# A change to a kernel

A Trainium2 kernel in raw Bass. Each change is traced through the code before it is run; then its result is given, and at the end why.

## The inputs

From the reference program:

~~~python
kernel_name = 'mk_adj_resnorm_d1_adj_r2_e5d22d'
_drawn_inputs = setup_inputs
def setup_inputs(seed: int=0):
    np.random.seed(seed)
    _w = jnp.asarray
    def _rec_inputs():
        import jax
        import jax.numpy as jnp
        _gk = jax.random.key(seed)
        x = 0.0002141 + 1 * jax.random.normal(jax.random.fold_in(_gk, 1), (128, 64, 384), jnp.float32)
        _a = jax.random.bernoulli(jax.random.fold_in(_gk, 2), 0.125, (128, 64, 64))
        _a = jnp.logical_or(_a, jnp.swapaxes(_a, -1, -2))
        _a = jnp.logical_or(_a, jnp.eye(64, dtype=bool))
        adj = _a.astype(jnp.int32)
        return (x, adj)
    x, adj = _rec_inputs()
    def _L0_gnn_setup():
        import jax, jax.numpy as jnp
        import numpy as np
        B, S, HID, DEP, DS, NTYPES = (8, 128, 384, 64, 384, 45)
        NEG = -1000000000.0
        key = jax.random.key(seed)
        ks = jax.random.split(key, 10)
        sc = lambda fan_in: 1.0 / np.sqrt(fan_in)
        return {'h': jax.random.normal(ks[0], (B, S, HID), dtype=jnp.float32), 'dep_type_matrix': jax.random.randint(ks[1], (B, S, S), 0, NTYPES), 'dep_emb_table': jax.random.normal(ks[2], (NTYPES, DEP), dtype=jnp.float32), 'W1_w': jax.random.normal(ks[3], (HID + DEP, DS), dtype=jnp.float32) * sc(HID + DEP), 'W1_b': jnp.zeros((DS,), dtype=jnp.float32), 'W2_w': jax.random.normal(ks[4], (HID + DEP, DS), dtype=jnp.float32) * sc(HID + DEP), 'W2_b': jnp.zeros((DS,), dtype=jnp.float32), 'gcn_w': jax.random.normal(ks[5], (HID, HID), dtype=jnp.float32) * sc(HID), 'gcn_b': jnp.zeros((HID,), dtype=jnp.float32), 'Wo_w': jax.random.normal(ks[6], (DS, HID), dtype=jnp.float32) * sc(DS), 'Wo_b': jnp.zeros((HID,), dtype=jnp.float32)}
    _L0_gnn_all = _L0_gnn_setup()
    _L0_gnn_in = {k: v for k, v in _L0_gnn_all.items() if k in ('dep_emb_table', 'W1_w', 'W1_b', 'W2_w', 'W2_b', 'gcn_w', 'gcn_b', 'Wo_w', 'Wo_b')}
    del _L0_gnn_all
    return {'x': x, 'adj': adj, 'L0_gnn_dep_emb_table': _L0_gnn_in['dep_emb_table'], 'L0_gnn_W1_w': _L0_gnn_in['W1_w'], 'L0_gnn_W1_b': _L0_gnn_in['W1_b'], 'L0_gnn_W2_w': _L0_gnn_in['W2_w'], 'L0_gnn_W2_b': _L0_gnn_in['W2_b'], 'L0_gnn_gcn_w': _L0_gnn_in['gcn_w'], 'L0_gnn_gcn_b': _L0_gnn_in['gcn_b'], 'L0_gnn_Wo_w': _L0_gnn_in['Wo_w'], 'L0_gnn_Wo_b': _L0_gnn_in['Wo_b']}
def setup_inputs(seed=0):
    import zlib
    import numpy as np
    out = dict(_drawn_inputs(seed))
    spreads = {'L0_gnn_W1_b': (0.0, 0.1),
     'L0_gnn_W2_b': (0.0, 0.1),
     'L0_gnn_gcn_b': (0.0, 0.1),
     'L0_gnn_Wo_b': (0.0, 0.1)}
    factors = {}
    for name, (base, spread) in spreads.items():
        noise = np.random.default_rng([zlib.crc32(name.encode()), seed]).standard_normal(out[name].shape)
        drawn = base * np.exp(spread * noise) if base else spread * noise
        out[name] = jnp.asarray(drawn.astype(out[name].dtype))
    for name, factor in factors.items():
        out[name] = (out[name] * factor).astype(out[name].dtype)
    return out
~~~

## The kernel

This version passes the check below. Parts that the changes do not touch are left out, as marked.

~~~python
from contextlib import ExitStack
import concourse.bass as bass
from concourse import mybir
F32 = mybir.dt.float32
F32R = mybir.dt.float32r
I32 = mybir.dt.int32
ALU = mybir.AluOpType
ACT = mybir.ActivationFunctionType
AX_X = mybir.AxisListType.X
AX_XY = mybir.AxisListType.XY
P = 128
SQUARE = 32
NEG = 1.0e9
EPS = 1e-5
WARM_UP = 384, 384, 192
SHARE = 256
def gnn_layernorm_kernel(nc, x, x_t, adj, adj_t, edge, biases, w1_t, w2_t, gcn_w, wo_w, wo_b, out):
    HID, TOKENS = x_t.shape
    NODES = adj.shape[2]
    EDIM, NTYPES = edge.shape[0], edge.shape[1] - 2 * HID
    C = HID // P
    PAIRS = 4
    GT = PAIRS * P
    GROUPS = TOKENS // GT
    HALVES = PAIRS // 2
    MIX = PAIRS * NODES
    LAST = GROUPS - 1
# ... lines 28 to 37 left out
    with ExitStack() as ctx:
        def sb(name, shape, dt=F32):
            return ctx.enter_context(nc.sbuf_tensor(name, shape, dt))
        def sem(name):
            return ctx.enter_context(nc.semaphore(name))
# ... lines 43 to 55 left out
        ident = sb("ident", [P, P])
# ... lines 57 to 79 left out
        u_row = sb("u_row", [P, HID])
        xu_row = sb("xu_row", [P, PAIRS])
        srow = sb("srow", [P, PAIRS])
        rel = sb("rel", [P, PAIRS, NODES])
        nmax = sb("nmax", [P, PAIRS])
        prob = sb("prob", [P, PAIRS, NODES])
        psum_row = sb("psum_row", [P, PAIRS])
        rsum = sb("rsum", [P, PAIRS])
        attn = sb("attn", [P, C, P])
        weights = sb("weights", [P, PAIRS, NODES])
        at_sb = sb("at_sb", [P, MIX])
        hs_sb = sb("hs_sb", [P, C, P])
        y_sb = sb("y_sb", [P, 2, PAIRS, HID])
        stats = sb("stats", [P, PAIRS, 6])
        mv = sb("mv", [P, 3 * PAIRS, 2])
        veps = sb("veps", [P, 3 * PAIRS])
        mhalf = sb("mhalf", [P, 3 * PAIRS])
        eps_sb = sb("eps_sb", [P, 3 * PAIRS])
        rstd = sb("rstd", [P, 3 * PAIRS])
        nmr = sb("nmr", [P, 3 * PAIRS])
        nmean = sb("nmean", [P, 1])
        adj_max = sb("adj_max", [P, PAIRS, NODES], I32)
        row_max = sb("row_max", [P, 1])
        all_max = sb("all_max", [1, 1])
        general = sb("general", [1, 1], I32)
        kinds = sb("kinds", [P, NTYPES], I32)
        ones = sb("ones", [P, 1])
        zero = sb("zero", [P, 1])
        c1_all = sb("c1_all", [P, C, NTYPES])
        c2_all = sb("c2_all", [P, C, NTYPES])
        c12_all = sb("c12_all", [P, C, NTYPES])
        u_all = sb("u_all", [P, C, NTYPES])
        r_all = sb("r_all", [P, C, NTYPES])
        k_all = sb("k_all", [P, NTYPES])
        xu_sb = sb("xu_sb", [P, NTYPES])
        xr_sb = sb("xr_sb", [P, NTYPES])
        onehot = sb("onehot", [P, NODES, NTYPES])
        pick_u = sb("pick_u", [P, NODES])
        pick_r = sb("pick_r", [P, P])
        edges = sb("edges", [P, NODES])
        u_sb = sb("u_sb", [P, C])
        u_diag = onehot[:].rearrange("p m t -> p (m t)")[:, PAIRS * HID:(PAIRS + 1) * HID]
        products = onehot[:].rearrange("p m t -> p (m t)")[:, 0:PAIRS * HID].rearrange("p (q d) -> p q d", d=HID)
        banks = ctx.enter_context(nc.psum_tensor("banks", [P, 8, 512], F32))
        bank = [banks[:, i, :] for i in range(8)]
        score = bank[0]
        SCORE0_BANK = bank[0], bank[7]
        GEMM_BANK = [bank[2], bank[3], bank[1]]
        PROJ_BANK = bank[4:7]
        PROJ1_BANK = bank[1:4]
        M_BANK = bank[4:7]
        U_BANK = bank[7]
        C_BANK = bank[3]
        C_WIDTH = 32
        WARM_BANK = bank[3]
        MIX_BANK = ((4, 4, 6), (5, 5, 7))
        BLOCKS = 0, 2, 1
        K_AT = C * NODES
# ... lines 138 to 186 left out
        negm = sem("negm")
        xb = sem("xb")
        proj_mm = sem("proj_mm")
        gt_ready = sem("gt_ready")
# ... lines 191 to 198 left out
        expd = sem("expd")
        normed = sem("normed")
        turned = sem("turned")
        at_ready = sem("at_ready")
        mix_begun = sem("mix_begun")
        mix_mm = sem("mix_mm")
        zhi = sem("zhi")
        zlo = sem("zlo")
        hshi = sem("hshi")
        less_ready = sem("less_ready")
        hslo = sem("hslo")
        out_mm = sem("out_mm")
        added = sem("added")
        statd = sem("statd")
        aggrd = sem("aggrd")
        veps_ready = sem("veps_ready")
        rstd_ready = sem("rstd_ready")
        y_ready = sem("y_ready")
        nmr_ready = sem("nmr_ready")
        y_end = sem("y_end")
        veps_end = sem("veps_end")
        nmean_ready = sem("nmean_ready")
        centred = sem("centred")
        tail_ready = sem("tail_ready")
        kinds_ready = sem("kinds_ready")
        zero_ready = sem("zero_ready")
        c_all_mm = sem("c_all_mm")
        c_all_ready = sem("c_all_ready")
        c12_ready = sem("c12_ready")
        tables_mm = sem("tables_mm")
        tables_ready = sem("tables_ready")
        pair_xt_loaded = sem("pair_xt_loaded")
        pair_x_loaded = sem("pair_x_loaded")
        pair_adj_loaded = sem("pair_adj_loaded")
        pair_x_mm = sem("pair_x_mm")
        pair_x_ready = sem("pair_x_ready")
        pair_pick = sem("pair_pick")
        pair_score_mm = sem("pair_score_mm")
        pair_rel = sem("pair_rel")
        pair_exp = sem("pair_exp")
        pair_rsum = sem("pair_rsum")
        pair_attn = sem("pair_attn")
        pair_turn_mm = sem("pair_turn_mm")
# ... lines 242 to 251 left out
        def is_general(eng):
            eng.wait_ge(general_ready, 1)
            return eng.value_load(general[0:1, 0:1], min_val=0, max_val=1) > 0
        def f32(ap):
            return ap.bitcast(F32)
        def out_bank(g, q):
            if static(g, LAST - 2) and HALVES <= q:
                return bank[(3, 2)[q - HALVES]]
            if static(g, LAST - 1):
                return bank[(3, 1, 6, 7)[q]]
            if static(g, LAST):
                return bank[(3, 1, 2, 4)[q]]
            return bank[(1, 2, 3, 1)[q]]
        def gemm_bank(g):
            return [bank[2], bank[4], bank[5]] if static(g, LAST) else GEMM_BANK
        def column(g, q):
            return q + PAIRS * max(g - (LAST - 2), 0) if isinstance(g, int) else q
        def y_home(g, slot):
            if static(g, LAST):
                return xt_sb[:, 0].rearrange("p c t -> p (c t)").rearrange("p (q d) -> p q d", d=HID)
            return y_sb[:, slot]
        def hs_home(g):
            return (xt_hi[:, 0], xt_lo[:, 0]) if static(g, LAST - 1) else (hs_hi, hs_lo)
        def mixed(f):
            at, b0, b1 = MIX * (f % 2), MIX_BANK[0][f], MIX_BANK[1][f]
            halves = banks[:, b0:b1 + 1, at:at + MIX]
            return halves.rearrange("p h (q n) -> p h q n", n=NODES)
        def by_graph(row):
            return row.rearrange("p (q h n) -> p h q n", h=2, n=NODES)
        def run(eng, body):
            body(0, 0)
            body(1, 1)
            with eng.Fori(0, (GROUPS - 4) // 2) as i:
                body(2 * i + 2, 0)
                body(2 * i + 3, 1)
            body(LAST - 1, 0)
            body(LAST, 1)
        def static(g, n):
            return isinstance(g, int) and g == n
        def before(g, n):
            return not isinstance(g, int) or g < n
        def half(g, slot):
            return g // 2 if isinstance(g, int) else (g - slot) // 2
        STORES = [HALVES * (GROUPS // 2), HALVES * (GROUPS // 2 - 1) + PAIRS + 1]
        block = ctx.enter_context(nc.Block())
        @block.sync
        def _(sp):
            def load_adj(g, slot):
                for e in range(2):
                    sp.dma_start(adj_sb[e * NODES:(e + 1) * NODES, slot], adj_rows[g][e]).then_inc(adj_loaded[slot], 16)
# ... lines 302 to 319 left out
            def body(g, par):
# ... lines 321 to 330 left out
                elif static(g, LAST - 1):
                    sp.wait_ge(score_mm, g + 1)
                    sp.wait_ge(xlo, g + 1)
                    sp.dma_start(y_home(LAST, 1), x_rows[LAST]).then_inc(y_last_loaded, 16)
                if static(g, 0) or static(g, 1):
                    return
# ... lines 337 to 350 left out
            for q in range(PAIRS - 1):
                sp.wait_ge(y_end, q + 5)
                sp.dma_start(out_rows[LAST][:, q], y_home(LAST, 1)[:, q]).then_inc(stored[1], 16)
            sp.wait_ge(y_ready, HALVES * (LAST - 2) + 1)
            sp.dma_start(out_rows[LAST][:, PAIRS - 1, 0:SHARE], y_home(LAST, 1)[:, PAIRS - 1, 0:SHARE]).then_inc(stored[1], 16)
            again = is_general(sp)
            for slot in range(2):
# ... lines 358 to 370 left out
        def _(pe):
            def three(acc, a_hi, a_lo, b_hi, b_lo, first, last):
                pe.matmul(acc, a_hi, b_hi, start=first, stop=False)
                pe.matmul(acc, a_hi, b_lo, start=False, stop=False)
                return pe.matmul(acc, a_lo, b_hi, start=False, stop=last)
            def proj(g, par, into=PROJ_BANK, parts=range(C * C)):
                for part in parts:
                    f, c = part // C, part % C
                    fs = slice(f * P, (f + 1) * P)
                    mm = three(into[f][:, 0:GT], m_hi[:, c, fs], m_lo[:, c, fs],
                               xt_hi[:, par, c, :], xt_lo[:, par, c, :], c == 0, c == C - 1)
                    if c == C - 1:
                        mm.then_inc(proj_mm, 1)
# ... lines 384 to 398 left out
            def gemm(g):
                for f in range(C):
                    fs = slice(f * P, (f + 1) * P)
                    if static(g, LAST):
                        pe.wait_ge(added, PAIRS * (g - 1))
                    elif not (static(g, 0) or static(g, LAST - 1) and f == C - 1):
                        pe.wait_ge(added, PAIRS * (g - 1) + f + 2)
                    for n, c in enumerate(BLOCKS):
# ... lines 407 to 411 left out
            def mix(g, par):
                pe.wait_ge(at_ready, g + 1)
                if static(g, 0):
                    pe.wait_ge(gt_ready, C)
                elif not static(g, LAST):
                    pe.wait_ge(gt_ready, C * (g + 2))
                pe.sem_inc(mix_begun, 1)
                def pass_of(*streams):
                    for q in range(PAIRS):
                        for f, h in streams:
                            at = MIX * (f % 2)
                            rows = slice(h * NODES, (h + 1) * NODES)
                            for e in range(2):
                                mm = pe.matmul(
                                    bank[MIX_BANK[h][f]][e * NODES:(e + 1) * NODES, at + q * NODES:at + (q + 1) * NODES],
                                    x_sb[rows, par, q, f * P + e * NODES:f * P + (e + 1) * NODES],
                                    at_sb[rows, q * NODES:(q + 1) * NODES], start=True, stop=True)
                    return mm
                pass_of((0, 1), (0, 0))
                pass_of((1, 1), (1, 0)).then_inc(mix_part, 1)
                pass_of((2, 1), (2, 0)).then_inc(mix_mm, 1)
            def out(g, q):
                if q < HALVES or static(g, LAST):
                    pe.wait_ge(hslo, C * (g + 1))
                if static(g, LAST) and q < HALVES:
                    pe.wait_ge(added, PAIRS * (g - 1) + q + 1)
                elif q == PAIRS - 1 and static(g, LAST - 2):
                    pe.wait_ge(hslo, C * (g + 1) + 1)
                elif q == PAIRS - 1 and before(g, LAST - 2):
                    pe.wait_ge(added, PAIRS * g + 1)
                ts = slice(q * P, (q + 1) * P)
                high, low = hs_home(g)
                for n, c in enumerate(BLOCKS):
                    mm = three(out_bank(g, q)[:, 0:HID], high[:, c, ts], low[:, c, ts], wo_hi[:, c, :], wo_lo[:, c, :],
                               n == 0, n == C - 1)
                mm.then_inc(out_mm, 1)
            def warm(n):
                pe.matmul(WARM_BANK[:, 0:n], zero[:].to_broadcast([P, P]), zero[:].to_broadcast([P, n]),
                          start=True, stop=True)
            pe.wait_ge(warm_zero, 1)
            for n in WARM_UP:
                warm(n)
            def m_stage(c):
                pe.wait_ge(w12_loaded[c], 32)
                for d in range(C):
                    mm = pe.matmul(M_BANK[d][:, 0:HID + 1], w1t_sb[:, c, d * P:(d + 1) * P], w2t_sb[:, c, :],
                                   start=(c == 0), stop=(c == C - 1))
                    if c == C - 1:
                        mm.then_inc(m_mm, 1)
            def r_stage(d):
                for c in range(C):
                    for e in range(2):
                        at = d * P + e * NODES
                        pe.matmul(score[e * NODES:(e + 1) * NODES, d * NODES:(d + 1) * NODES],
                                  w2t_sb[:, c, at:at + NODES], c1_sb[:, c:c + 1].to_broadcast([P, NODES]),
                                  start=(c == 0), stop=(c == C - 1))
            pe.wait_ge(zero_column, 1)
# ... lines 469 to 473 left out
            for c in range(C):
                mm = pe.matmul(C_BANK[:, 2 * c * C_WIDTH:2 * (c + 1) * C_WIDTH], edge_sb[:, NTYPES + c * P:NTYPES + (c + 1) * P],
                               pair, start=True, stop=True)
            mm.then_inc(c_mm, 1)
            pe.wait_ge(c2_ready, 2)
            for d in range(C):
                for e in range(2):
                    at = d * P + e * NODES
                    pe.matmul(M_BANK[d][e * NODES:(e + 1) * NODES, HID:HID + 1], w1t_sb[:, 0, at:at + NODES],
                              c2_sb[:, 0:1], start=False, stop=False)
            m_stage(1)
            m_stage(2)
# ... lines 486 to 490 left out
            pe.matmul(score[:, K_AT:K_AT + C], ones[:].to_broadcast([P, P]), c12_sb[:],
                      start=True, stop=True).then_inc(rk_mm, 1)
            pe.wait_ge(m_lo_ready, C)
            pe.wait_ge(u_sb_ready, 1)
# ... lines 495 to 497 left out
            pe.wait_ge(u_diag_ready, 1)
            pe.matmul(U_BANK[:, 0:HID], ones[:].to_broadcast([P, P]), u_diag, start=True, stop=True).then_inc(u_mm, 1)
            proj(0, 0, PROJ_BANK, range(C, C * C))
            pe.wait_ge(xlo, 2)
# ... lines 502 to 530 left out
            pe.wait_ge(rowmax_ready, 1)
            pe.wait_ge(at_ready, GROUPS)
            pe.transpose(score[0:1, 0:P], row_max[:], ident[:]).then_inc(rowmax_mm, 1)
            with pe.If(is_general(pe)):
                for slot in range(2):
# ... lines 536 to 553 left out
                with pe.Fori(0, TOKENS // P) as n:
# ... lines 555 to 570 left out
                    pe.wait_ge(pair_pick, 6 * n + 3)
                    pe.matmul(score[:, 0:P], pick_r[:], ident[:], start=False, stop=True).then_inc(pair_score_mm, 1)
                    pe.wait_ge(pair_attn, n + 1)
                    pe.transpose(score[:, P:2 * P], attn[:, 0, :], ident[:]).then_inc(pair_turn_mm, 1)
                    pe.wait_ge(pair_at_ready, n + 1)
                    for f in range(C):
# ... lines 577 to 585 left out
        def _(act):
# ... lines 587 to 591 left out
            def split_x(g, slot):
                act.wait_ge(xt_loaded[slot], 16 * (half(g, slot) + 1))
                act.copy(xt_hi[:, slot], xt_sb[:, slot]).then_inc(xhi, 1)
            def project_out(g, of=PROJ_BANK, parts=range(C)):
                for f in parts:
                    act.wait_ge(proj_mm, C * g + f + 1)
                    act.activation(gt_sb[:, f, :], of[f][:, 0:GT], ACT.Identity,
                                   bias=r_sb[:, f:f + 1]).then_inc(gt_ready, 1)
            def row_terms(g):
                act.wait_ge(xu_ready, g + 1)
                act.activation(srow[:], xu_row[:], ACT.Identity, bias=k_sb[:, 0:1]).then_inc(srow_ready, 1)
            def normalise_last(g, slot, n, pairs):
                act.wait_ge(nmr_ready, n)
                for q in pairs:
                    at = column(g, q)
                    a = act.activation(y_home(g, slot)[:, q, :], y_home(g, slot)[:, q, :], ACT.Identity,
                                       bias=nmr[:, at:at + 1], scale=rstd[:, at:at + 1])
                a.then_inc(y_end, 1)
            act.wait_ge(xt0_loaded, 16)
            for c in range(C):
                act.copy(xt_hi[:, 0, c, 0:GT // 2], xt_sb[:, 0, c, 0:GT // 2]).then_inc(xt0_hi, 1)
            act.wait_ge(xt_loaded[0], 16)
            act.copy(xt_hi[:, 0, :, GT // 2:GT], xt_sb[:, 0, :, GT // 2:GT]).then_inc(xhi, 1)
            for d in range(C):
                act.wait_ge(m_mm, d + 1)
                act.copy(m_hi[:, d, :], M_BANK[d][:, 0:HID]).then_inc(m_hi_ready, 1)
            split_x(1, 1)
            act.wait_ge(gcn_loaded, 16)
            act.copy(gcn_hi[:], gcn_sb[:]).then_inc(gcn_hi_ready, 1)
            act.wait_ge(rk_ready, 2)
            project_out(0)
            row_terms(0)
            act.wait_ge(wo_loaded, 16)
            act.copy(wo_hi[:], wo_sb[:]).then_inc(wo_hi_ready, 1)
            def weigh(g):
                if static(g, 0):
                    act.wait_ge(masked_half, 3)
                else:
                    act.wait_ge(masked, 3 * (g + 1))
                for q in range(PAIRS):
                    if static(g, 0) and q == HALVES:
                        act.wait_ge(masked, 3)
                    a = act.activation(prob[:, q, :], rel[:, q, :], ACT.Exp, bias=nmax[:, q:q + 1],
                                       accum_out=psum_row[:, q:q + 1])
                a.then_inc(expd, 1)
            def split_z(g):
                act.wait_ge(mix_part, g + 1)
                for n, f in enumerate(BLOCKS):
                    if n == 1:
                        act.wait_ge(mix_mm, g + 1)
                    elif n == C - 1:
                        act.wait_ge(zlo, C * g + 1)
                    act.copy(by_graph(z_hi[:, f, :]), mixed(f)).then_inc(zhi, 1)
            def hidden(g):
                if static(g, 0):
                    act.wait_ge(ngb_ready, 1)
                else:
                    act.wait_ge(hslo, C * g)
                for f in range(C):
                    act.wait_ge(gemm_mm, C * g + f + 1)
                    act.activation(hs_home(g)[0][:, f, :], gemm_bank(g)[f][:, 0:GT], ACT.Relu,
                                   bias=gb_sb[:, f:f + 1]).then_inc(hshi, 1)
                    act.wait_ge(hshi, C * g + f + 1)
                    act.activation(less_sb[:, f, :], f32(hs_home(g)[0][:, f, :]), ACT.Identity,
                                   bias=ngb_sb[:, f:f + 1]).then_inc(less_ready, 1)
            def body(g, par):
                if static(g, 0):
                    weigh(g)
                    project_out(1, PROJ1_BANK)
                    return
                split_z(g - 1)
                if static(g, 1):
                    row_terms(g)
                    split_x(g + 1, 1 - par)
                weigh(g)
                hidden(g - 1)
                if before(g, LAST - 1):
                    split_x(g + 2, par)
                if before(g, LAST):
                    project_out(g + 1)
                    row_terms(g + 1)
                else:
                    split_z(g)
                    normalise_last(LAST - 2, 1, 1, (0, 1))
                    normalise_last(LAST - 2, 1, 1, (2, 3))
                    hidden(g)
            run(act, body)
            normalise_last(LAST - 1, 0, 2, (0, 1))
            normalise_last(LAST - 1, 0, 3, (2, 3))
            for q in range(PAIRS - 1):
                normalise_last(LAST, 1, q + 4, (q,))
            end, at = y_home(LAST, 1)[:, PAIRS - 1, SHARE:HID], column(LAST, PAIRS - 1)
            act.wait_ge(nmean_ready, 1)
            act.activation(end, end, ACT.Identity, bias=nmean[:, 0:1]).then_inc(centred, 1)
            act.wait_ge(rstd_ready, LAST + 5)
            act.wait_ge(centred, 1)
            act.activation(end, end, ACT.Identity, bias=zero[:, 0:1], scale=rstd[:, at:at + 1]).then_inc(tail_ready, 1)
            act.wait_ge(tail_ready, 1)
            act.dma_start(out_rows[LAST][:, PAIRS - 1, SHARE:HID], end).then_inc(stored[1], 16)
            with act.If(is_general(act)):
                with act.Fori(0, TOKENS // P) as n:
                    act.wait_ge(pair_rel, 5 * (n + 1))
                    act.activation(prob[:, 0, :], rel[:, 0, :], ACT.Exp, bias=nmax[:, 0:1],
                                   accum_out=psum_row[:, 0:1]).then_inc(pair_exp, 1)
                    act.wait_ge(pair_turn_mm, n + 1)
                    act.copy(at_sb[:, 0:P], score[:, P:2 * P]).then_inc(pair_at_ready, 1)
                    act.wait_ge(pair_mix_mm, n + 1)
                    for f in range(C):
                        a = act.activation(hs_sb[:, f, 0:P], bank[5][:, f * P:(f + 1) * P], ACT.Relu,
                                           bias=gb_sb[:, f:f + 1])
                    a.then_inc(pair_hs_ready, 1)
        @block.vector
        def _(dve):
            def row_products(g, slot):
                dve.wait_ge(x_loaded[slot], 16 * (half(g, slot) + 1))
                if not static(g, 0):
                    dve.wait_ge(srow_ready, g)
                for q in range(PAIRS):
                    a = dve.scalar_tensor_tensor(products[:, q, :], x_sb[:, slot, q, :], 1.0, u_row[:], ALU.mult, ALU.mult,
                                                 accum_out=xu_row[:, q:q + 1])
                a.then_inc(xu_ready, 1)
            def add_x(g, slot, q):
                if q == 0:
                    dve.wait_ge(xb, g + 1)
                dve.wait_ge(out_mm, PAIRS * g + q + 1)
                dve.tensor_tensor(y_home(g, slot)[:, q, :], out_bank(g, q)[:, 0:HID], y_home(g, slot)[:, q, :],
                                  ALU.add).then_inc(added, 1)
            def statistics(g, slot, q):
                dve.wait_ge(added, PAIRS * g + q + 1)
                dve.bn_stats(stats[:, q, :], y_home(g, slot)[:, q, :]).then_inc(statd, 1)
            def residual(g, slot, q):
                add_x(g, slot, q)
                statistics(g, slot, q)
            def moments(g, pairs):
                for q in pairs:
                    a = dve.bn_aggr(mv[:, column(g, q), :], stats[:, q, :])
                a.then_inc(aggrd, 1)
            def normalise(g, slot, n, pairs):
                dve.wait_ge(rstd_ready, n)
                for q in pairs:
                    at = column(g, q)
                    a = dve.tensor_scalar(y_home(g, slot)[:, q, :], y_home(g, slot)[:, q, :], mv[:, at, 0:1], rstd[:, at:at + 1],
                                          ALU.subtract, ALU.mult)
                a.then_inc(y_ready, 1)
            dve.memset(zero[:], 0.0).then_inc(warm_zero, 1)
# ... lines 737 to 756 left out
            for c in range(C):
                dve.wait_ge(xt0_hi, c + 1)
                dve.tensor_tensor(xt_lo[:, 0, c, 0:GT // 2], xt_sb[:, 0, c, 0:GT // 2],
                                  f32(xt_hi[:, 0, c, 0:GT // 2]), ALU.subtract).then_inc(xt0_lo, 1)
            for d in range(C):
                dve.wait_ge(m_hi_ready, d + 1)
                dve.tensor_tensor(m_lo[:, d, :], M_BANK[d][:, 0:HID], f32(m_hi[:, d, :]),
                                  ALU.subtract).then_inc(m_lo_ready, 1)
            dve.tensor_copy(u_sb[:], banks[:, 4:7, HID]).then_inc(u_sb_ready, 1)
            dve.wait_ge(ident_ready, 1)
            dve.wait_ge(u_sb_ready, 1)
            for d in range(C):
                a = dve.tensor_scalar(u_diag[:, d * P:(d + 1) * P], ident[:], u_sb[:, d:d + 1], None, ALU.mult)
            a.then_inc(u_diag_ready, 1)
            dve.wait_ge(rk_mm, 1)
            dve.tensor_copy(r_sb[:], score[:, 0:K_AT:NODES]).then_inc(rk_ready, 1)
            dve.tensor_reduce(k_sb[:], score[:, K_AT:K_AT + C], AX_X, ALU.add).then_inc(rk_ready, 1)
            dve.wait_ge(u_mm, 1)
            dve.tensor_copy(u_row[:], U_BANK[:, 0:HID]).then_inc(u_ready, 1)
            dve.wait_ge(u_ready, 1)
            row_products(0, 0)
            dve.wait_ge(gcn_hi_ready, 1)
            dve.tensor_tensor(gcn_lo[:], gcn_sb[:], f32(gcn_hi[:]), ALU.subtract).then_inc(gcn_lo_ready, 1)
            def most(slot):
                dve.tensor_tensor(adj_max[:], adj_max[:], adj_sb[:, slot], ALU.max).then_inc(adjmax, 1)
            def low_z(g):
                for n, f in enumerate(BLOCKS):
                    dve.wait_ge(zhi, C * g + n + 1)
                    for h in range(HALVES):
                        a = dve.tensor_tensor(by_graph(z_lo[:, f, :])[:, h], mixed(f)[:, h],
                                              by_graph(f32(z_hi[:, f, :]))[:, h], ALU.subtract)
                    a.then_inc(zlo, 1)
            def low_hidden(g, f):
                dve.wait_ge(less_ready, C * g + f + 1)
                dve.scalar_tensor_tensor(hs_home(g)[1][:, f, :], gemm_bank(g)[f][:, 0:GT], ngb_sb[:, f:f + 1],
                                         less_sb[:, f, :], ALU.max, ALU.subtract).then_inc(hslo, 1)
            def turn(g):
                dve.wait_ge(normed, 2 * (g + 1))
                dve.transpose(at_sb[:], weights[:].rearrange("p q n -> p (q n)")).then_inc(turned, 1)
                if static(g, LAST):
                    low_hidden(g - 1, 0)
                dve.wait_ge(turned, g + 1)
                crossed = at_sb[:].rearrange("p (q n) -> p q n", n=NODES)
                for to, of in ((1, 0), (0, 1), (3, 2), (2, 3)):
                    i, j = of % 2 * SQUARE, to % 2 * SQUARE
                    a = dve.transpose(crossed[to * SQUARE:(to + 1) * SQUARE, :, i:i + SQUARE],
                                      weights[of * SQUARE:(of + 1) * SQUARE, :, j:j + SQUARE])
                a.then_inc(at_ready, 1)
            def mask_scores(pairs, into, slot, done, count):
                qs = slice(pairs.start, pairs.stop)
                for q in pairs:
                    a = dve.scalar_tensor_tensor(rel[:, q, :], into[:, q * NODES:(q + 1) * NODES],
                                                 srow[:, q:q + 1], adj_sb[:, slot, q, :], ALU.add, ALU.mult)
                a.then_inc(done, 1)
                dve.wait_ge(done, count + 1)
                dve.tensor_tensor(rel[:, qs], rel[:, qs], neg_sb[:, slot, qs], ALU.add).then_inc(done, 1)
                dve.wait_ge(done, count + 2)
                dve.tensor_reduce(nmax[:, qs], rel[:, qs], AX_X, ALU.max, negate=True).then_inc(done, 1)
            def body(g, par):
                if not static(g, 0):
                    low_z(g - 1)
                dve.wait_ge(score_half if static(g, 0) else score_mm, g + 1)
# ... lines 819 to 826 left out
                if not (static(g, 0) or static(g, 1) or static(g, LAST)):
                    dve.wait_ge(statd, PAIRS * (g - 1))
                if static(g, 0):
                    dve.wait_ge(max_zero, 1)
                else:
                    dve.wait_ge(adjmax, g)
                most(par)
                if not (static(g, 0) or static(g, 1) or static(g, LAST)):
                    moments(g - 2, range(PAIRS))
                dve.wait_ge(expd, g + 1)
                dve.reciprocal(rsum[:], psum_row[:]).then_inc(normed, 1)
# ... lines 838 to 844 left out
                if before(g, LAST):
                    row_products(g + 1, 1 - par)
                if not (static(g, 0) or static(g, 1) or static(g, LAST)):
                    for h in range(HALVES):
                        normalise(g - 2, par, g - 1, (2 * h, 2 * h + 1))
                if not (static(g, 0) or static(g, 1)):
                    for f in range(1 if static(g, LAST) else 0, C):
                        low_hidden(g - 1, f)
                if before(g, LAST):
                    if not static(g, 0):
                        for q in range(PAIRS - 1 if static(g, LAST - 1) else PAIRS):
                            residual(g - 1, 1 - par, q)
                    return
                residual(g - 2, par, 3)
                dve.wait_ge(statd, PAIRS * (g - 1))
                moments(g - 2, range(PAIRS))
                low_z(g)
                residual(g - 1, 1 - par, 0)
                residual(g - 1, 1 - par, 1)
                dve.wait_ge(statd, PAIRS * (g - 1) + 2)
                moments(g - 1, (0, 1))
                dve.wait_ge(adjmax, GROUPS)
                dve.tensor_reduce(row_max[:], adj_max[:], AX_XY, ALU.max).then_inc(rowmax_ready, 1)
                for f in range(C):
                    low_hidden(g, f)
                residual(g - 1, 1 - par, 2)
                residual(g - 1, 1 - par, 3)
                dve.wait_ge(statd, PAIRS * g)
                moments(g - 1, (2, 3))
            run(dve, body)
            for q in range(PAIRS):
                residual(LAST, 1, q)
                dve.wait_ge(statd, PAIRS * LAST + q + 1)
                moments(LAST, (q,))
            end, at = y_home(LAST, 1)[:, PAIRS - 1, :], column(LAST, PAIRS - 1)
            dve.wait_ge(aggrd, LAST + 5)
            dve.tensor_scalar(veps[:, at:at + 1], mv[:, at, 1:2], EPS, None, ALU.add).then_inc(veps_end, 1)
            dve.tensor_scalar(nmean[:], mv[:, at, 0:1], -1.0, None, ALU.mult).then_inc(nmean_ready, 1)
            dve.wait_ge(rowmax_mm, 1)
            dve.tensor_reduce(all_max[:], score[0:1, 0:P], AX_X, ALU.max).then_inc(allmax_ready, 1)
            dve.wait_ge(allmax_ready, 1)
            dve.tensor_scalar(general[:], all_max[:], 1.0, None, ALU.is_gt).then_inc(general_ready, 1)
            dve.wait_ge(rstd_ready, LAST + 5)
            dve.tensor_scalar(end[:, 0:SHARE], end[:, 0:SHARE], mv[:, at, 0:1], rstd[:, at:at + 1],
                              ALU.subtract, ALU.mult).then_inc(y_ready, 1)
            with dve.If(is_general(dve)):
                dve.memset(ones[:], 1.0)
                dve.memset(pick_r[:], 0.0).then_inc(zero_ready, 1)
                dve.wait_ge(c_all_mm, 1)
                for n, (c_all, b_sb) in enumerate(((c1_all, b1_sb), (c2_all, b2_sb))):
                    for c in range(C):
                        a = dve.tensor_scalar(c_all[:, c, :], bank[1 + n][:, c * NTYPES:(c + 1) * NTYPES],
                                              b_sb[:, c:c + 1], None, ALU.add)
                a.then_inc(c_all_ready, 1)
                dve.wait_ge(c_all_ready, 1)
                dve.tensor_tensor(c12_all[:], c1_all[:], c2_all[:], ALU.mult).then_inc(c12_ready, 1)
                dve.wait_ge(tables_mm, 1)
                for c in range(C):
                    dve.tensor_copy(u_all[:, c, :], bank[3][:, c * NTYPES:(c + 1) * NTYPES])
                    dve.tensor_copy(r_all[:, c, :], bank[4][:, c * NTYPES:(c + 1) * NTYPES])
                dve.tensor_copy(k_all[:], bank[5][:, 0:NTYPES]).then_inc(tables_ready, 1)
                dve.wait_ge(tables_ready, 1)
                dve.wait_ge(zero_ready, 1)
                dve.wait_ge(kinds_ready, 1)
                def spread(row):
                    return row.rearrange("p (o t) -> p o t", o=1).to_broadcast([P, NODES, NTYPES])
                with dve.Fori(0, TOKENS // P) as n:
# ... lines 912 to 918 left out
                    for side, row in ((1, xr_sb), (0, xu_sb)):
                        done = 6 * n + (0 if side else 3)
                        if not side:
                            dve.wait_ge(pair_pick, done)
                        dve.tensor_tensor(onehot[:], adj_sb[:, side, 0, :].rearrange("p (m o) -> p m o", o=1)
# ... lines 924 to 948 left out
                    dve.wait_ge(pair_rel, 5 * n + 4)
                    dve.tensor_reduce(nmax[:, 0:1], rel[:, 0, :], AX_X, ALU.max, negate=True).then_inc(pair_rel, 1)
                    dve.wait_ge(pair_exp, n + 1)
                    dve.reciprocal(rsum[:, 0:1], psum_row[:, 0:1]).then_inc(pair_rsum, 1)
# ... lines 953 to 964 left out
                    dve.wait_ge(pair_y, 3 * n + 2)
                    dve.bn_stats(stats[:, 0, :], y_sb[:, 0, 0, :]).then_inc(pair_y, 1)
                    dve.wait_ge(pair_y, 3 * (n + 1))
                    dve.tensor_copy(stats[:, 1, :], stats[:, 0, :])
                    dve.bn_aggr(mv[:, 0, :], stats[:, 0, :]).then_inc(pair_aggr, 1)
                    dve.wait_ge(pair_rstd, n + 1)
                    dve.tensor_scalar(y_sb[:, 0, 0, :], y_sb[:, 0, 0, :], mv[:, 0, 0:1], rstd[:, 0:1],
                                      ALU.subtract, ALU.mult).then_inc(pair_y_ready, 1)
        @block.gpsimd
        def _(pool):
            def split_x(g, slot):
                pool.wait_ge(xhi, g + 1)
                pool.tensor_tensor(xt_lo[:, slot], xt_sb[:, slot], f32(xt_hi[:, slot]),
                                   ALU.subtract).then_inc(xlo, 1)
            def mask(g, slot):
                pool.tensor_scalar(neg_sb[:, slot], adj_sb[:, slot], NEG, -NEG, ALU.mult, ALU.add).then_inc(negm, 1)
            def bias_x(g, slot):
                if static(g, LAST):
                    pool.wait_ge(y_last_loaded, 16)
                else:
                    pool.wait_ge(y_loaded[slot], 16 * (half(g, slot) + 1))
                pool.tensor_tensor(y_home(g, slot), y_home(g, slot),
                                   wob_sb[:].rearrange("p (o n) -> p o n", o=1).to_broadcast([P, PAIRS, HID]),
                                   ALU.add).then_inc(xb, 1)
            def inverse_std(n, g, qs):
                qs = slice(column(g, qs.start), column(g, qs.start) + qs.stop - qs.start)
                pool.wait_ge(aggrd, n)
                pool.tensor_tensor(veps[:, qs], mv[:, qs, 1], eps_sb[:, qs], ALU.add).then_inc(veps_ready, 1)
                pool.wait_ge(veps_ready, n)
                pool.tensor_tensor(rstd[:, qs], veps[:, qs], mhalf[:, qs], ALU.pow).then_inc(rstd_ready, 1)
            def shift(n, g, pairs):
                pool.wait_ge(rstd_ready, n)
                for q in pairs:
                    at = column(g, q)
                    a = pool.tensor_scalar(nmr[:, at:at + 1], mv[:, at, 0:1], rstd[:, at:at + 1], -1.0, ALU.mult, ALU.mult)
                a.then_inc(nmr_ready, 1)
            pool.memset(mhalf[:], -0.5)
            pool.memset(eps_sb[:], EPS)
            pool.iota(kinds[:], pattern=[[1, NTYPES]], base=0, channel_multiplier=0).then_inc(kinds_ready, 1)
            pool.memset(ident[:], 0.0).then_inc(ident_zero, 1)
            pool.wait_ge(ident_zero, 1)
            pool.affine_select(out=ident[:], in_=ident[:], compare_op=ALU.not_equal, fill=1.0, base=0,
                               pattern=[[-1, P]], channel_multiplier=1).then_inc(ident_ready, 1)
            pool.wait_ge(xhi, 1)
            pool.tensor_tensor(xt_lo[:, 0, :, GT // 2:GT], xt_sb[:, 0, :, GT // 2:GT],
                               f32(xt_hi[:, 0, :, GT // 2:GT]), ALU.subtract).then_inc(xlo, 1)
            split_x(1, 1)
            pool.wait_ge(adj_loaded[0], 32)
            mask(0, 0)
            pool.wait_ge(wob_loaded, 16)
            def body(g, par):
                if not (static(g, 0) or static(g, 1) or static(g, LAST)):
                    inverse_std(g - 1, g - 2, slice(0, PAIRS))
                pool.wait_ge(normed, 2 * (g + 1))
                if before(g, LAST):
                    pool.wait_ge(adj_loaded[1 - par], 32 * (half(g + 1, 1 - par) + 1))
                if static(g, 1):
                    pool.wait_ge(wo_hi_ready, 1)
                    pool.tensor_tensor(wo_lo[:], wo_sb[:], f32(wo_hi[:]), ALU.subtract).then_inc(wo_lo_ready, 1)
                    pool.wait_ge(xu_ready, g + 2)
                elif not (static(g, 0) or static(g, LAST)):
                    pool.wait_ge(y_ready, HALVES * (g - 1))
                if not static(g, 0):
                    bias_x(g - 1, 1 - par)
                if static(g, LAST):
                    bias_x(g, par)
                    inverse_std(g - 1, g - 2, slice(0, PAIRS))
                    shift(g - 1, g - 2, range(PAIRS))
                    for h in range(HALVES):
                        inverse_std(g + h, g - 1, slice(2 * h, 2 * h + 2))
                        shift(g + h, g - 1, (2 * h, 2 * h + 1))
                    return
                mask(g + 1, 1 - par)
                if before(g, LAST - 1):
                    split_x(g + 2, par)
            run(pool, body)
            for q in range(PAIRS - 1):
                inverse_std(LAST + 2 + q, LAST, slice(q, q + 1))
                shift(LAST + 2 + q, LAST, (q,))
            end = slice(column(LAST, PAIRS - 1), column(LAST, PAIRS - 1) + 1)
            pool.wait_ge(veps_end, 1)
            pool.tensor_tensor(rstd[:, end], veps[:, end], mhalf[:, end], ALU.pow).then_inc(rstd_ready, 1)
            with pool.If(is_general(pool)):
                with pool.Fori(0, TOKENS // P) as n:
                    pool.wait_ge(pair_aggr, n + 1)
                    pool.tensor_tensor(veps[:, 0:1], mv[:, 0, 1:2], eps_sb[:, 0:1], ALU.add).then_inc(pair_veps, 1)
                    pool.wait_ge(pair_veps, n + 1)
                    pool.tensor_tensor(rstd[:, 0:1], veps[:, 0:1], mhalf[:, 0:1], ALU.pow).then_inc(pair_rstd, 1)
def kernel(x, adj, L0_gnn_dep_emb_table, L0_gnn_W1_w, L0_gnn_W1_b, L0_gnn_W2_w, L0_gnn_W2_b,
           L0_gnn_gcn_w, L0_gnn_gcn_b, L0_gnn_Wo_w, L0_gnn_Wo_b):
    import numpy as np
    import concourse.bacc as bacc
    from concourse.bass_utils import run_bass_kernel_spmd
# ... lines 1058 to 1060 left out
    def columns(b):
        return np.asarray(b).reshape(-1, P).T
# ... lines 1063 to 1074 left out
    }
    nc = bacc.Bacc("TRN2", target_bir_lowering=False, num_devices=1)
    arrays, args = {}, []
    for name, a in laid_out.items():
        a = np.ascontiguousarray(a)
        arrays[f"in_{name}_dram"] = a
        args.append(nc.dram_tensor(f"in_{name}_dram", a.shape, mybir.dt.from_np(a.dtype), kind="ExternalInput").ap())
    out = nc.dram_tensor("out_0_dram", x.shape, F32, kind="ExternalOutput").ap()
# ... lines 1083 to 1086 left out
~~~

## The check

Each version is built for the chip and then run in the instruction-level simulator with its race detector on. The run must end, and the outputs must be finite and agree with the reference within bounds. A version can fail by a data race, a semaphore race, a deadlock, NaN or inf, wrong values, a read of memory that it has not written, or a refusal by the build. The simulator fills memory that was never written with NaN and refuses most reads of bytes that still belong to an earlier tile.

## Change 1, to the kernel above

~~~diff
--- before.py
+++ after.py
@@ -98,6 +98,9 @@
         rstd = sb("rstd", [P, 3 * PAIRS])
         nmr = sb("nmr", [P, 3 * PAIRS])
         nmean = sb("nmean", [P, 1])
+        ident_r = sb("ident_r", [P, P], F32R)
+        end_hi = sb("end_hi", [P, HID], F32R)
+        end_lo = sb("end_lo", [P, HID], F32R)
         adj_max = sb("adj_max", [P, PAIRS, NODES], I32)
         row_max = sb("row_max", [P, 1])
         all_max = sb("all_max", [1, 1])
@@ -217,6 +220,9 @@
         nmr_ready = sem("nmr_ready")
         y_end = sem("y_end")
         veps_end = sem("veps_end")
+        ident_r_ready = sem("ident_r_ready")
+        end_hi_ready = sem("end_hi_ready")
+        end_lo_ready = sem("end_lo_ready")
         nmean_ready = sem("nmean_ready")
         centred = sem("centred")
         tail_ready = sem("tail_ready")
@@ -441,9 +447,15 @@
                     pe.wait_ge(added, PAIRS * g + 1)
                 ts = slice(q * P, (q + 1) * P)
                 high, low = hs_home(g)
+                end = static(g, LAST) and q == PAIRS - 1
+                if end:
+                    pe.wait_ge(ident_r_ready, 1)
+                    pe.wait_ge(end_lo_ready, 1)
+                    pe.matmul(out_bank(g, q)[:, 0:HID], ident_r[:], end_hi[:], start=True, stop=False)
+                    pe.matmul(out_bank(g, q)[:, 0:HID], ident_r[:], end_lo[:], start=False, stop=False)
                 for n, c in enumerate(BLOCKS):
                     mm = three(out_bank(g, q)[:, 0:HID], high[:, c, ts], low[:, c, ts], wo_hi[:, c, :], wo_lo[:, c, :],
-                               n == 0, n == C - 1)
+                               n == 0 and not end, n == C - 1)
                 mm.then_inc(out_mm, 1)
             def warm(n):
                 pe.matmul(WARM_BANK[:, 0:n], zero[:].to_broadcast([P, P]), zero[:].to_broadcast([P, n]),
@@ -672,6 +684,8 @@
                     row_terms(g + 1)
                 else:
                     split_z(g)
+                    act.wait_ge(xb, GROUPS)
+                    act.copy(end_hi[:], y_home(g, par)[:, PAIRS - 1, :]).then_inc(end_hi_ready, 1)
                     normalise_last(LAST - 2, 1, 1, (0, 1))
                     normalise_last(LAST - 2, 1, 1, (2, 3))
                     hidden(g)
@@ -682,7 +696,7 @@
                 normalise_last(LAST, 1, q + 4, (q,))
             end, at = y_home(LAST, 1)[:, PAIRS - 1, SHARE:HID], column(LAST, PAIRS - 1)
             act.wait_ge(nmean_ready, 1)
-            act.activation(end, end, ACT.Identity, bias=nmean[:, 0:1]).then_inc(centred, 1)
+            act.activation(end, out_bank(LAST, PAIRS - 1)[:, SHARE:HID], ACT.Identity, bias=nmean[:, 0:1]).then_inc(centred, 1)
             act.wait_ge(rstd_ready, LAST + 5)
             act.wait_ge(centred, 1)
             act.activation(end, end, ACT.Identity, bias=zero[:, 0:1], scale=rstd[:, at:at + 1]).then_inc(tail_ready, 1)
@@ -775,6 +789,7 @@
             dve.tensor_copy(u_row[:], U_BANK[:, 0:HID]).then_inc(u_ready, 1)
             dve.wait_ge(u_ready, 1)
             row_products(0, 0)
+            dve.tensor_copy(ident_r[:], ident[:]).then_inc(ident_r_ready, 1)
             dve.wait_ge(gcn_hi_ready, 1)
             dve.tensor_tensor(gcn_lo[:], gcn_sb[:], f32(gcn_hi[:]), ALU.subtract).then_inc(gcn_lo_ready, 1)
             def most(slot):
@@ -872,10 +887,15 @@
                 dve.wait_ge(statd, PAIRS * g)
                 moments(g - 1, (2, 3))
             run(dve, body)
-            for q in range(PAIRS):
+            for q in range(PAIRS - 1):
                 residual(LAST, 1, q)
                 dve.wait_ge(statd, PAIRS * LAST + q + 1)
                 moments(LAST, (q,))
+            total = out_bank(LAST, PAIRS - 1)[:, 0:HID]
+            dve.wait_ge(out_mm, PAIRS * GROUPS)
+            dve.bn_stats(stats[:, PAIRS - 1, :], total).then_inc(statd, 1)
+            dve.wait_ge(statd, PAIRS * GROUPS)
+            moments(LAST, (PAIRS - 1,))
             end, at = y_home(LAST, 1)[:, PAIRS - 1, :], column(LAST, PAIRS - 1)
             dve.wait_ge(aggrd, LAST + 5)
             dve.tensor_scalar(veps[:, at:at + 1], mv[:, at, 1:2], EPS, None, ALU.add).then_inc(veps_end, 1)
@@ -885,7 +905,7 @@
             dve.wait_ge(allmax_ready, 1)
             dve.tensor_scalar(general[:], all_max[:], 1.0, None, ALU.is_gt).then_inc(general_ready, 1)
             dve.wait_ge(rstd_ready, LAST + 5)
-            dve.tensor_scalar(end[:, 0:SHARE], end[:, 0:SHARE], mv[:, at, 0:1], rstd[:, at:at + 1],
+            dve.tensor_scalar(end[:, 0:SHARE], total[:, 0:SHARE], mv[:, at, 0:1], rstd[:, at:at + 1],
                               ALU.subtract, ALU.mult).then_inc(y_ready, 1)
             with dve.If(is_general(dve)):
                 dve.memset(ones[:], 1.0)
@@ -1028,6 +1048,8 @@
                     bias_x(g - 1, 1 - par)
                 if static(g, LAST):
                     bias_x(g, par)
+                    pool.wait_ge(end_hi_ready, 1)
+                    pool.tensor_tensor(end_lo[:], y_home(g, par)[:, PAIRS - 1, :], f32(end_hi[:]), ALU.subtract).then_inc(end_lo_ready, 1)
                     inverse_std(g - 1, g - 2, slice(0, PAIRS))
                     shift(g - 1, g - 2, range(PAIRS))
                     for h in range(HALVES):
~~~

### Trace

1. The diff, hunk by hunk.
- Hunks 1 and 2 add SBUF tensors `ident_r` [128,128], `end_hi` and `end_lo` [128,384], all F32R, and semaphores `ident_r_ready`, `end_hi_ready`, `end_lo_ready`.
- Hunk 3, PE `out(LAST, 3)`: two identity matmuls of `end_hi` and `end_lo` into `out_bank(LAST, 3)`, the first with `start=True`; `three` loses its start there.
- Hunk 4, ACT body at LAST: waits `xb >= GROUPS`, copies `y_home(g, par)[:, 3, :]` to `end_hi`.
- Hunk 5, ACT tail: the centring activation reads `out_bank(LAST, 3)[:, SHARE:HID]` instead of SBUF.
- Hunk 6, DVE: copies `ident` to `ident_r`.
- Hunk 7, DVE tail: `add_x` for q = 3 is dropped; `bn_stats` reads `total` in PSUM.
- Hunk 8, DVE: the last `tensor_scalar` reads `total[:, 0:SHARE]`.
- Hunk 9, Pool at LAST: `end_lo = y_home[:, 3] - end_hi`.

2. Numbers. TOKENS = 128·64 = 8192, GT = 512, GROUPS = 16, LAST = 15, C = 3, HID = 384, SHARE = 256. `out_bank(15, q)` is `bank[(3, 1, 2, 4)[q]]`, so the last pair sits in bank 4. SBUF grows by 512 + 1536 + 1536 = 3584 bytes per partition; the total cannot be formed from the printed allocations.

3. `ident_r`. DVE waited `dve.wait_ge(ident_ready, 1)` earlier in its stream, before `u_diag`, so `ident` is complete at the copy. PE waits `ident_r_ready >= 1` before reading. The matmul operands `ident_r` and `end_hi` are both F32R, written by compute engines as F32R, and the output is 384 fp32 columns, within one bank.

4. `end_hi` and `end_lo`. Pool runs `bias_x(g - 1)` for g = 1..15, giving `xb` = 15, then `bias_x(15)`, giving 16. ACT's wait `xb >= 16` is met exactly by the write of `y_home(15)`, itself behind `y_last_loaded`. Pool's subtraction waits `end_hi_ready`, which follows `xb >= 16`, so its read of its own `bias_x` output is ordered through ACT. PE waits `end_lo_ready`, which implies `end_hi_ready`. Both tensors are written once, before their first read.

5. Does the new ACT wait close a cycle? Pool at g = 15 needs `normed >= 32`, then `y_ready >= HALVES * (g - 1)` is skipped by `not (static(g, 0) or static(g, LAST))`. `normed` follows `expd` 16 from `weigh(15)`, which ACT issues before the new wait; one of its increments is in left-out lines. `bias_x(14)` needs `y_loaded[0]`, and DVE already needed `xb >= 15` in `add_x(14, 0)`. So `xb` reaches 16 without anything later on ACT.

6. Does the new Pool wait close a cycle? `end_hi_ready` needs ACT through `hidden(14)` and `split_z(15)`. `split_z(15)` waits `mix_part`, `mix_mm` 16 and `zlo >= 46`. `zlo` 46 comes from DVE `low_z(15)`, which follows `residual(13, 3)` (`out_mm >= 56`) and `moments(13)`. Neither waits on Pool's `inverse_std(14, 13)`; `normalise` is skipped at LAST. `hidden(14)` needs `gemm_mm` for group 14, whose printed waits are on `added`, from `xb >= 14`. Pool's delayed `shift` feeds `normalise_last(13)`, which ACT issues after the copy. On the printed lines the chain runs forward only; the PE body order is left out.

7. Accumulation in bank 4. `start=True` on the `end_hi` matmul clears the written-bits and overwrites columns 0:384; the `end_lo` matmul and the nine `three` matmuls add, the last with stop. `pe.wait_ge(hslo, C * (g + 1))` = 48 precedes them, so `low_hidden(15, 1)` and ACT's Relu read of bank 4 (`gemm_bank` = banks 2, 4, 5) are finished. The sum is x + bias + projection, the value `add_x` formed before.

8. Counts in the DVE tail. `added` ends at 63 instead of 64; the highest printed waits are `added >= 63` in `statistics(15, 2)` and 58 on PE. Waits in left-out lines are not judged. `statd`: 60 after group 14, 61..63 for q = 0..2, 64 from the new `bn_stats`, matching `PAIRS * GROUPS`. `out_mm` reaches 64 at `out(15, 3)`. `aggrd`: 13 for groups 0..12, 14 for group 13, 16 after group 14, 20 after four more, matching `LAST + 5`.

9. `end` in SBUF. ACT writes columns 256:384 after `nmean_ready`, which follows `out_mm` 64 and so `end_lo_ready`; the earlier reads by ACT and Pool are done. DVE writes columns 0:256, disjoint.

10. Bank 4 readers in the tail. DVE `bn_stats` on `total` ends before `statd` 64, hence before `nmean_ready`, hence before ACT's read: ordered. Is ACT's `activation(end, out_bank(...)[:, SHARE:HID], ...)` ordered against DVE's `tensor_scalar(end[:, 0:SHARE], total[:, 0:SHARE], ...)`?
- ACT's read starts after `nmean_ready >= 1` and signals only `centred`, which only ACT waits on.
- DVE's read starts after `rowmax_mm`, `allmax_ready` and `rstd_ready >= 20`.
- `rstd_ready` 20 comes from Pool after `veps_end`, which DVE raises itself; no ACT semaphore is in that chain. `rowmax_mm` comes from PE after `rowmax_ready` and `at_ready`, both DVE.
- ACT's `wait_ge(rstd_ready, LAST + 5)` comes after its bank read, and ACT never waits on `y_ready`.
- ACT may still be behind `normalise_last(15, 1, 6, (2,))` when DVE reaches its read, or may overlap it.
No wait orders the two in either direction. Both span all 128 partitions of bank 4, at disjoint columns.

11. Do disjoint columns and read-only access make it safe? The Trainium skill, page "PSUM — Partial Sum Buffer", states that a ScalarE read and a VectorE read of one bank and quadrant collide, at disjoint columns too, raising `PSUM_COLLISION` with wrong data for the readers. Before the change both instructions read SBUF, so the conflict is new. The kernel splits such work elsewhere by waits, as in `act.wait_ge(zlo, C * g + 1)`; here none was added.

12. Remaining place: the general branch, where PE may write bank 4 again. `adj` holds only 0 and 1, so `all_max > 1.0` is false and the branch is not entered.

13. Weighing. Operands, counts, accumulation flags and values close in steps 3 to 9, and no cycle appears. Space and left-out `added` waits stay unverified but show no fault in the printed lines. The one fault found is the unordered ACT and DVE pair on bank 4, missing an ordering on every schedule. The forecast is a PSUM bank conflict reported as a data race at the tail; a pass remains possible if read-against-read pairs on disjoint columns go unreported.

Verdict before the run: it fails with a data race (chance of passing: 30 in 100).

### Result

The version failed with a data race.

~~~text
PsumBankConflict: PSUM bank conflict (core 0): DVE READ(banks) and the earlier Activation READ(banks) both use PSUM bank 4, partitions 0-31, and nothing orders them: the earlier instruction is Activation instruction #314 and engine DVE is only synchronized with Activation instructions through #306.
Prior Instruction I-1879 : ACT Activation wait:S[nmean_ready]>=1 out=[dt.float32@xt_sb_set+1408:[[3072, 128], [1, 128]]] in=[dt.float32@banks_set+2304:[[4096, 128], [1, 128]], dt.float32@nmean_set:[[1, 128], [1, 1]], 1, 0] func=ActivationFunctionType.Identity  update:S[centred]++1
Current Instruction I-2483 : DVE TensorScalarPtr wait:S[rstd_ready]>=20 out=[dt.float32@xt_sb_set+1152:[[3072, 128], [1, 256]]] in=[dt.float32@banks_set+2048:[[4096, 128], [1, 256]], dt.float32@mv_set+22:[[24, 128], [1, 1]], dt.float32@rstd_set+11:[[12, 128], [1, 1]]] op0=AluOpType.subtract reverse0=False op1=AluOpType.mult reverse1=False apply_transpose=False is_tensor_scalar_addr=False is_scalar_tensor_tensor=False is_tensor_tensor_scan=False negate_second_output=False  update:S[y_ready]++1
~~~

## Trying a fix

Step 10 found this fault: Activation #314, I-1879, reads bank 4 at +2304 and raises `centred`; DVE's I-2483, at +2048, waits only for `rstd_ready` 20 and knows Activation through #306. A repair can make DVE wait for `centred`.

~~~diff
--- before.py
+++ after.py
@@ -906,4 +906,5 @@
             dve.tensor_scalar(general[:], all_max[:], 1.0, None, ALU.is_gt).then_inc(general_ready, 1)
             dve.wait_ge(rstd_ready, LAST + 5)
+            dve.wait_ge(centred, 1)
             dve.tensor_scalar(end[:, 0:SHARE], total[:, 0:SHARE], mv[:, at, 0:1], rstd[:, at:at + 1],
                               ALU.subtract, ALU.mult).then_inc(y_ready, 1)
~~~

`centred` rises once, when ACT's read of bank 4 completes, so DVE's read then follows it. ACT needs only `nmean_ready`, raised earlier by DVE, and the `nmr_ready` counts up to 6 from Pool, fed by earlier `moments`; no cycle closes. DVE's `bn_stats` is already ordered before ACT's read by `nmean_ready`. The remaining risk is a second fault hidden until now, such as rounding or a left-out wait on `added` 64. Chance of passing: 88 in 100.

The patched version passed the check.

The run confirms that waiting for `centred` orders DVE's read of bank 4 after ACT's, with no cycle, count error or second fault that the check sees; the patched version was not run on a chip. The patch cures the fault. It gives up the overlap of these two reads and keeps the whole change. Making DVE wait for `centred` is one repair and not the only one: an ordering the other way, with ACT's read of bank 4 after DVE's, would also separate the two reads. The general branch was not entered, so the run shows nothing of bank 4's use there.

## Why change 1 failed

The deciding rule is in the Trainium skill, page "PSUM — Partial Sum Buffer": two engines must be kept apart per bank and quadrant, read against read and disjoint columns included. Before the change both instructions worked on `end` in SBUF, so no PSUM bank was shared. A chip can be harmed when the two reads overlap: that page reports `PSUM_COLLISION`, and mostly wrong data for colliding readers (not run on a chip).

The trace in hindsight. Steps 10 and 11 decided it, and both hold. Steps 5, 6 and 8 rested in part on left-out lines (a `normed` increment, the PE body order, unseen `added` waits) and said so. The first result settles step 13's doubt: read-against-read pairs on disjoint columns are reported. The passing run of the patched version settles that the added SBUF fits, that the F32R operands build and keep the values within bounds, and that the new waits close no cycle with these inputs.

To carry over. When a change makes two engines access one PSUM bank in the same quadrant, by reads or writes, as when operands move there from SBUF, check for a semaphore path from the end of one access to the start of the other, in either direction. Disjoint columns and read-only access in the same bank and quadrant do not make the pair safe.
